# A change to a kernel

A Trainium2 kernel in Tile for eight cores. Each change is traced through the code before it is run; then its result is given, and at the end why.

## The inputs

From the reference program:

~~~python
kernel_name = 'mk_flamingo_gated_d1_seqx_r4_84fd6c'
~~~

The reference program's inputs, by name, type and shape, before any split over the cores:

~~~text
x: bfloat16 [4, 1024, 256]
ctx_768: bfloat16 [4, 77, 192]
g_xattn: bfloat16 [1]
g_ffn: bfloat16 [1]
L0_xattn_ln1_g: bfloat16 [256]
L0_xattn_ln1_b: bfloat16 [256]
L0_xattn_ln2_g: bfloat16 [192]
L0_xattn_ln2_b: bfloat16 [192]
L0_xattn_Wq: bfloat16 [256, 256]
L0_xattn_bq: bfloat16 [256]
L0_xattn_Wk: bfloat16 [192, 256]
L0_xattn_bk: bfloat16 [256]
L0_xattn_Wv: bfloat16 [192, 256]
L0_xattn_bv: bfloat16 [256]
L0_xattn_Wo: bfloat16 [256, 256]
L0_xattn_bo: bfloat16 [256]
L0_ffn_gate_w: bfloat16 [256, 8]
L0_ffn_gate_b: bfloat16 [8]
L0_ffn_w1: bfloat16 [8, 256, 1024]
L0_ffn_b1: bfloat16 [8, 1024]
L0_ffn_w2: bfloat16 [8, 1024, 256]
L0_ffn_b2: bfloat16 [8, 256]
~~~

## The kernel

This version passes the check below.

~~~python
from concourse import bass, mybir
from concourse.libnrt import PhysicalAddress, get_dma_mask_from_physical, logical_to_physical_core_id
F32 = mybir.dt.float32
BF = mybir.dt.bfloat16
F16 = mybir.dt.float16
I32 = mybir.dt.int32
U32 = mybir.dt.uint32
AF = mybir.ActivationFunctionType
ALU = mybir.AluOpType
AX = mybir.AxisListType
ET = mybir.EngineType
EPS = 1e-5
CHIP = 8
ARMS = 256
def input_shard_spec():
    return {
        "x": (("core_a", "core_b"), "hbm", None),
        "ctx_768": (("core_a", "core_b"), None, None),
    }
def kernel(tc, ins, outs):
    nc = tc.nc
    V, S, T, G = nc.vector, nc.scalar, nc.tensor, nc.gpsimd
    out = outs[0]
    ins = {k: v[tuple(slice(None) for _ in v.shape)] for k, v in ins.items()}
    with (
        tc.sbuf_pool(name="const", bufs=1) as cp,
        tc.sbuf_pool(name="work", bufs=2) as wp,
        tc.psum_pool(name="ps", bufs=1) as pp,
        tc.manual_schedule(),
    ):
        def st(shape, dt=BF, name="t"):
            return cp.tile(shape, dt, name=name)
        def pm(shape, dt=F32, tag="m", bufs=2, name="pm"):
            return pp.tile(shape, dt, name=name, tag=tag, bufs=bufs)
        S.preload_act_table_set("natural_log_exp_and_others")
        xa = "L0_xattn_"
        ca = st([128, 8], BF, "ca")
        cb = st([128, 8], BF, "cb")
        gg = st([128, 2], BF, "gg")
        V.memset(ca[:], 0.0)
        def colload(eng, t, i, key, p=128):
            eng.dma_start(out=t[:p, i:i + 2], in_=ins[key].rearrange("(k p) -> p k", p=p))
        def wload(key, p, name):
            w = st([p, 2, 256], BF, name)
            nc.sync.dma_start(out=w[:], in_=ins[xa + key].rearrange("(k p) e -> p k e", p=p))
            return w
        w1, w2 = [None] * 8, [None] * 8
        def load_w1(e):
            w1[e] = st([128, 2, 1024], BF, f"w1_{e}")
            nc.sync.dma_start(out=w1[e][:], in_=ins["L0_ffn_w1"][e].rearrange("(k p) h -> p k h", p=128))
        def load_w2(e):
            w2[e] = st([128, 8, 256], BF, f"w2_{e}")
            nc.sync.dma_start(out=w2[e][:], in_=ins["L0_ffn_w2"][e].rearrange("(c p) d -> p c d", p=128))
        ctx = st([77, 192], BF, "ctx")
        nc.sync.dma_start(out=ctx[:], in_=ins["ctx_768"][0])
        x_sb = [st([128, 2, 256], BF, f"x{h}") for h in range(2)]
        xv = ins["x"][0].rearrange("(h p j) d -> h p j d", h=2, j=2)
        nc.sync.dma_start(out=x_sb[0][:], in_=xv[0])
        colload(nc.sync, ca, 0, xa + "ln2_g", 96)
        wk = wload("Wk", 96, "wk")
        wq = wload("Wq", 128, "wq")
        nc.sync.dma_start(out=x_sb[1][:], in_=xv[1])
        colload(nc.sync, cb, 0, xa + "ln1_g")
        wv = wload("Wv", 96, "wv")
        wo = wload("Wo", 128, "wo")
        colload(nc.sync, cb, 6, xa + "bo")
        bo = st([1, 256], BF, "bo")
        nc.sync.dma_start(out=bo[:], in_=ins[xa + "bo"].unsqueeze(0))
        gw = st([128, 2, 8], BF, "gw")
        nc.sync.dma_start(out=gw[:], in_=ins["L0_ffn_gate_w"].rearrange("(k p) e -> p k e", p=128))
        load_w1(0)
        b1r = st([64, 128], BF, "b1r")
        nc.sync.dma_start(out=b1r[:], in_=ins["L0_ffn_b1"].rearrange("e (c f) -> (e c) f", f=128))
        gbb = st([128, 8], BF, "gbb")
        nc.sync.dma_start(out=gbb[:], in_=ins["L0_ffn_gate_b"].unsqueeze(0).broadcast_to([128, 8]))
        load_w2(0)
        b2 = st([8, 256], BF, "b2")
        nc.sync.dma_start(out=b2[:], in_=ins["L0_ffn_b2"])
        for e in range(1, 8):
            load_w1(e)
            load_w2(e)
        colload(G, ca, 2, xa + "ln2_b", 96)
        io1 = st([128, 256], F16, "io1")
        G.iota(io1[:], pattern=[[1, 256]], base=1, channel_multiplier=0, allow_small_or_imprecise_dtypes=True)
        iop = st([128, 1], F32, "iop")
        G.iota(iop[:], pattern=[[0, 1]], base=1, channel_multiplier=1, allow_small_or_imprecise_dtypes=True)
        colload(G, ca, 4, xa + "bk")
        colload(G, cb, 2, xa + "ln1_b")
        colload(G, cb, 4, xa + "bq")
        colload(G, ca, 6, xa + "bv")
        G.dma_start(out=gg[:, 0:1], in_=ins["g_xattn"].unsqueeze(0).broadcast_to([128, 1]))
        G.dma_start(out=gg[:, 1:2], in_=ins["g_ffn"].unsqueeze(0).broadcast_to([128, 1]))
        io8 = st([128, 2, 2, 8], F32, "io8")
        G.iota(io8[:], pattern=[[0, 2], [0, 2], [1, 8]], base=0, channel_multiplier=0, allow_small_or_imprecise_dtypes=True)
        ones = st([128, 128], BF, "ones")
        V.memset(ones[:], 1.0)
        o256 = st([128, 128], BF, "o256")
        V.memset(o256[:], 1.0 / 256)
        ybank = [pp.tile([128, 512], F32, name=f"yb{i}") for i in range(2)]
        for yb in ybank:
            V.memset(yb[:], 0.0)
        ident = st([128, 128], BF, "ident")
        U = st([128, 128], BF, "U")
        AG = [st([128, 88], BF, f"AG{k}") for k in range(2)]
        VOG = st([77, 264], BF, "VOG")
        tg = st([128, 2], F32, "tg")
        kT = [st([128, 88], BF, f"kT{k}") for k in range(2)]
        vT = [st([128, 77], BF, f"vT{k}") for k in range(2)]
        for k in range(2):
            V.memset(kT[k][:], 0.0)
        bqp = st([128, 2], BF, "bqp")
        eps = st([128, 2], F32, "eps")
        V.memset(eps[:, 0:1], EPS)
        V.memset(eps[:, 1:2], EPS * EPS)
        def rstd(dst, var):
            S.activation(dst, var, AF.Ln, bias=eps[:dst.shape[0], 0:1])
            S.activation(dst, dst, AF.Exp, scale=-0.5)
        H = [dict() for _ in range(2)]
        NV = {}
        def attn(h):
            d = H[h]
            def t(shape, dt, name):
                return st(shape, dt, f"{name}{h}")
            x = x_sb[h]
            mv = t([128, 2, 2], F32, "mvx")
            bb = [t([128, 6], F32, f"bb{j}_") for j in range(2)]
            V.bn_stats(out=bb[0][:], in_=x[:, 0, :])
            yield
            V.bn_stats(out=bb[1][:], in_=x[:, 1, :])
            for j in range(2):
                V.bn_aggr(out=mv[:, j, :], in_=bb[j][:])
            vv = t([128, 2], F32, "vv")
            rs = t([128, 2], F32, "rsx")
            S.activation(vv[:], mv[:, :, 1], AF.Ln, bias=eps[:, 1:2], scale=1.0 + EPS)
            S.activation(rs[:], vv[:], AF.Exp, scale=-0.5)
            sd = t([128, 2], F32, "sdx")
            S.activation(sd[:], vv[:], AF.Exp, scale=0.5)
            yield
            z = t([128, 2, 256], BF, "z")
            for j in range(2):
                (V if h == 0 else G).tensor_scalar(out=z[:, j, :], in0=x[:, j, :], scalar1=mv[:, j, 0:1], scalar2=rs[:, j:j + 1], op0=ALU.subtract, op1=ALU.mult)
            yield
            pt = pm([128, 2, 2, 128], BF) if h == 0 else ybank[0][:, 0:256].bitcast(BF).rearrange("p (a b c) -> p a b c", a=2, b=2)
            for j in range(2):
                for k in range(2):
                    T.transpose(pt[:, k, j, :], z[:, j, k * 128:(k + 1) * 128], ident[:])
            yield
            zT = t([128, 2, 2, 128], BF, "zT")
            V.tensor_copy(out=zT[:], in_=pt[:, :])
            yield
            ps = pm([128, 2, 88], F32) if h == 0 else ybank[1][:, 0:176].rearrange("p (a b) -> p a b", a=2)
            for j in range(2):
                for k in range(2):
                    T.matmul(ps[:, j, 0:85], lhsT=zT[:, k, j, :], rhs=AG[k][:, 0:85], start=(k == 0), stop=False)
                for k in range(2):
                    T.matmul(ps[:, j, 0:85], lhsT=bqp[:, k:k + 1].to_broadcast([128, 128]), rhs=kT[k][:, 0:85], start=False, stop=(k == 1))
            yield
            nm = t([128, 2], F32, "nm")
            V.tensor_reduce(out=nm[:], in_=ps[:, :, 0:77], axis=AX.X, op=ALU.min)
            P = t([128, 2, 77], BF, "P")
            sm = t([128, 2], F32, "sm")
            for j in range(2):
                S.activation(P[:, j, :], ps[:, j, 0:77], AF.Exp, bias=nm[:, j:j + 1], scale=-1.0, accum_out=sm[:, j:j + 1])
            yield
            Pn = t([128, 2, 77], BF, "Pn")
            for j in range(2):
                V.reciprocal(out=sm[:, j:j + 1], in_=sm[:, j:j + 1])
                V.tensor_scalar(out=Pn[:, j, :], in0=P[:, j, :], scalar1=sm[:, j:j + 1], scalar2=None, op0=ALU.mult)
            lgz = t([128, 2, 8], F32, "lgz")
            for j in range(2):
                S.activation(lgz[:, j, :], ps[:, j, 77:85], AF.Copy, scale=sd[:, j:j + 1])
            yield
            pP = pm([128, 2, 128], BF) if h == 0 else ybank[0][:, 256:384].bitcast(BF).rearrange("p (a b) -> p a b", a=2)
            for j in range(2):
                T.transpose(pP[:77, j, :], Pn[:, j, :], ident[:])
            yield
            PT = t([77, 2, 128], BF, "PT")
            (V.tensor_copy if h == 0 else S.copy)(PT[:], pP[:77, :])
            yield
            pos_ = []
            for j in range(2):
                po = pm([128, 264], F32, *(("m", 2) if h == 0 else ("ph", 4)))
                T.matmul(po[:, 0:256], lhsT=ident[:], rhs=x[:, j, :], start=True, stop=False)
                T.matmul(po[:, 0:256], lhsT=PT[:, j, :], rhs=VOG[:, 0:256], start=False, stop=True)
                T.matmul(po[:, 256:264], lhsT=PT[:, j, :], rhs=VOG[:, 256:264], start=True, stop=True)
                pos_.append(po)
            yield
            x2 = t([128, 2, 256], F32, "x2")
            mv2 = t([128, 2, 2], F32, "mv2")
            lg = t([128, 2, 8], F32, "lg")
            bc = [t([128, 6], F32, f"bc{j}_") for j in range(2)]
            for j in range(2):
                V.bn_stats(out=bc[j][:], in_=pos_[j][:, 0:256])
                V.tensor_tensor(out=lg[:, j, :], in0=pos_[j][:, 256:264], in1=lgz[:, j, :], op=ALU.add)
            for j in range(2):
                V.bn_aggr(out=mv2[:, j, :], in_=bc[j][:])
            rs2 = t([128, 2], F32, "rs2")
            rstd(rs2[:], mv2[:, :, 1])
            yield
            nmr = t([128, 2], F32, "nmr")
            xn = t([128, 2, 256], BF, "xn")
            V.scalar_tensor_tensor(out=nmr[:], in0=mv2[:, :, 0], scalar=-1.0, in1=rs2[:], op0=ALU.mult, op1=ALU.mult)
            V.tensor_tensor(out=lg[:], in0=lg[:], in1=rs2[:].unsqueeze(2).to_broadcast([128, 2, 8]), op=ALU.mult)
            V.tensor_tensor(out=lg[:], in0=lg[:], in1=gbb[:].unsqueeze(1).to_broadcast([128, 2, 8]), op=ALU.add)
            for j in range(2):
                S.activation(xn[:, j, :], pos_[j][:, 0:256], AF.Identity, bias=nmr[:, j:j + 1], scale=rs2[:, j:j + 1])
            m8 = t([128, 2, 8], F32, "m8")
            ix = t([128, 2, 8], U32, "ix")
            for j in range(2):
                V.max(out=m8[:, j, :], in_=lg[:, j, :])
            for j in range(2):
                V.max_index(out=ix[:, j, :], in_max=m8[:, j, :], in_values=lg[:, j, :])
            yield
            oh = t([128, 2, 2, 8], F32, "oh")
            V.tensor_tensor(out=oh[:], in0=io8[:], in1=ix[:, :, 0:2].unsqueeze(3).to_broadcast([128, 2, 2, 8]), op=ALU.is_equal)
            sel = t([128, 2, 8], BF, "sel")
            V.tensor_tensor(out=sel[:], in0=oh[:, :, 0, :], in1=oh[:, :, 1, :], op=ALU.add)
            for j in range(2):
                S.copy(x2[:, j, :], pos_[j][:, 0:256])
            yield
            if h == 0:
                NV["pr"] = pm([128, 2, 5, 8], F32, "ph", 4)
                V.memset(NV["pr"][0:1, 1, 4, :], 1.0)
            prt = NV["pr"]
            pr = prt[:, :, 2 * h:2 * h + 2, :]
            T.matmul(pr[:, 1], lhsT=ones[:], rhs=sel[:], start=True, stop=True)
            T.matmul(pr[:, 0], lhsT=U[:], rhs=sel[:], start=True, stop=True)
            yield
            row = t([1, 2, 8], I32, "row")
            lr1 = t([128, 2, 8], F32, "lr1")
            ex = t([128, 2, 8], F32, "ex")
            why = "token counts of one 128-token tile (at least 1), and 1 + their running sums"
            def vload(r, eng):
                return nc.values_load_multi_w_load_instructions(r, engines=[eng], min_val=1, max_val=257, skip_runtime_bounds_check_because=why)[1]
            if h == 1:
                rown = t([1, 8], I32, "rown")
                V.tensor_reduce(out=rown[:], in_=prt[0:1, 1].rearrange("p j e -> p e j"), axis=AX.X, op=ALU.max)
                NV["T"] = vload(rown[:], ET.PE)
                NV["S"] = vload(rown[:], ET.Activation)
            V.tensor_tensor(out=lr1[:], in0=pr[:, 0], in1=sel[:], op=ALU.mult)
            d.update(xn=xn, lr1=lr1, x2=x2)
            V.memset(ex[:], 0.0)
            sx(h, 0, V)
            if h == 1:
                NV["V"] = vload(rown[:], ET.DVE)
                for e in range(3, 8):
                    for k in range(2):
                        sx(k, e, G)
            yield
            for j in range(2):
                V.tensor_tensor_scan(out=ex[:, j, 1:8], data0=ones[:, 0:7], data1=pr[:, 1, j, 0:7], initial=0.0, op0=ALU.mult, op1=ALU.add)
            V.tensor_scalar(out=row[:], in0=ex[0:1], scalar1=1.0, scalar2=None, op0=ALU.add)
            t1 = t([128, 2, 8], F32, "t1")
            V.tensor_tensor(out=t1[:], in0=ex[:], in1=pr[:, 0], op=ALU.add)
            sx(h, 1, V)
            d["ysl"] = [[t([128, 392], BF, f"ysl{j}{dh}_") for dh in range(2)] for j in range(2)]
            yield
            flat = row[:].rearrange("p a e -> p (a e)")
            d["b"] = [vload(flat, ET.DVE), vload(flat, ET.Activation)]
            sx(h, 2, V)
            yield
            t2 = t([128, 2, 2, 8], F32, "t2")
            V.tensor_tensor(out=t2[:], in0=oh[:], in1=t1[:].unsqueeze(2).to_broadcast([128, 2, 2, 8]), op=ALU.mult)
            ge = t([128, 2, 8], F32, "ge")
            V.tensor_tensor(out=ge[:], in0=m8[:], in1=m8[:, :, 0:1].to_broadcast([128, 2, 8]), op=ALU.subtract)
            S.activation(ge[:], ge[:], AF.Exp)
            pos = t([128, 2, 2], F32, "pos")
            V.tensor_reduce(out=pos[:], in_=t2[:], axis=AX.X, op=ALU.add)
            yield
            gs = t([128, 2], F32, "gs")
            V.tensor_reduce(out=gs[:], in_=ge[:], axis=AX.X, op=ALU.add)
            V.reciprocal(out=gs[:], in_=gs[:])
            V.tensor_scalar(out=gs[:], in0=gs[:], scalar1=tg[:, 1:2], scalar2=None, op0=ALU.mult)
            gt = t([128, 2, 2], F32, "gt")
            V.tensor_tensor(out=gt[:], in0=ge[:, :, 0:2], in1=gs[:].unsqueeze(2).to_broadcast([128, 2, 2]), op=ALU.mult)
            yield
            V.tensor_tensor(out=oh[:], in0=oh[:], in1=gt[:].unsqueeze(3).to_broadcast([128, 2, 2, 8]), op=ALU.mult)
            gm = t([128, 2, 8], BF, "gm")
            V.tensor_tensor(out=gm[:], in0=oh[:, :, 0, :], in1=oh[:, :, 1, :], op=ALU.add)
            d["GT"] = []
            d["gT"] = []
            for j in range(2):
                Gm = t([128, 2, 256], BF, f"Gm{j}_")
                for c in range(2):
                    V.tensor_scalar(out=Gm[:, c, :], in0=io1[:], scalar1=pos[:, j, c:c + 1], scalar2=gt[:, j, c:c + 1], op0=ALU.is_equal, op1=ALU.mult)
                    yield
                pGT = pm([128, 3, 128], F32)
                T.matmul(pGT[:8, 2, :], lhsT=gm[:, j, :], rhs=ident[:], start=True, stop=True)
                for sb in range(2):
                    for c in range(2):
                        T.matmul(pGT[:, sb, :], lhsT=Gm[:, c, sb * 128:(sb + 1) * 128], rhs=ident[:], start=(c == 0), stop=(c == 1))
                yield
                GT = t([128, 2, 128], BF, f"GT{j}_")
                S.copy(GT[:], pGT[:, 0:2, :])
                gT = t([8, 128], BF, f"gT{j}_")
                V.tensor_copy(out=gT[:], in_=pGT[:8, 2, :])
                d["GT"].append(GT)
                d["gT"].append(gT)
                yield
        def sx(h, e, eng):
            Sx = st([128, 2, 128], BF, f"Sx{h}_{e}")
            for j in range(2):
                eng.tensor_scalar(out=Sx[:, j, :], in0=io1[:, 0:128], scalar1=H[h]["lr1"][:, j, e:e + 1], scalar2=None, op0=ALU.is_equal)
            H[h][f"S{e}"] = Sx
        bs = st([77, 6], F32, "bs")
        mvc = st([77, 2], F32, "mvc")
        rsc = st([77, 1], F32, "rsc")
        V.bn_stats(out=bs[:], in_=ctx[:])
        V.bn_aggr(out=mvc[:], in_=bs[:])
        rstd(rsc[:], mvc[:, 1:2])
        V.tensor_scalar(out=ident[:], in0=io1[:, 0:128], scalar1=iop[:, 0:1], scalar2=None, op0=ALU.is_equal)
        genA, genB = attn(0), attn(1)
        next(genA)
        zc = st([77, 192], BF, "zc")
        V.tensor_scalar(out=zc[:], in0=ctx[:], scalar1=mvc[:, 0:1], scalar2=rsc[:, 0:1], op0=ALU.subtract, op1=ALU.mult)
        pz = [pm([96, 128], BF) for k in range(2)]
        for k in range(2):
            T.transpose(pz[k][:, :77], zc[:, k * 96:(k + 1) * 96], ident[:77, :77])
        pq = pm([128, 2, 256], BF, "ph", 4)
        for ek in range(2):
            for dk in range(2):
                T.transpose(pq[:, ek, dk * 128:(dk + 1) * 128], wq[:, dk, ek * 128:(ek + 1) * 128], ident[:])
        caf = st([128, 8], F32, "caf")
        V.tensor_copy(out=caf[:, 0:4], in_=ca[:, 0:4])
        next(genA)
        x2T = [st([96, 77], BF, f"x2T{k}") for k in range(2)]
        S.activation(x2T[1][:], pz[1][:, :77], AF.Identity, bias=caf[:96, 3:4], scale=caf[:96, 1:2])
        V.tensor_scalar(out=x2T[0][:], in0=pz[0][:, :77], scalar1=caf[:96, 0:1], scalar2=caf[:96, 2:3], op0=ALU.mult, op1=ALU.add)
        next(genB)
        next(genB)
        def proj(w, tags):
            ps_ = []
            for m in range(2):
                p = pm([128, 77], F32, *tags[m])
                for k in range(2):
                    T.matmul(p[:], lhsT=w[:, k, m * 128:(m + 1) * 128], rhs=x2T[k][:], start=(k == 0), stop=(k == 1))
                ps_.append(p)
            return ps_
        def proj_out(p, dst, bc):
            V.tensor_scalar(out=dst[0][:, 0:77], in0=p[0][:], scalar1=caf[:, bc:bc + 1], scalar2=None, op0=ALU.add)
            S.activation(dst[1][:, 0:77], p[1][:], AF.Identity, bias=caf[:, bc + 1:bc + 2])
        ph_, m_, xg_ = ("ph", 4), ("m", 2), ("ph", 4)
        wqT = st([128, 2, 256], BF, "wqT")
        S.copy(wqT[:], pq[:])
        pk = proj(wk, (ph_, ph_))
        V.tensor_copy(out=caf[:, 4:6], in_=ca[:, 4:6])
        proj_out(pk, kT, 4)
        next(genA)
        next(genB)
        cbf = st([128, 8], F32, "cbf")
        V.tensor_copy(out=cbf[:, 0:6], in_=cb[:, 0:6])
        g1n = st([128, 2], F32, "g1n")
        V.tensor_scalar(out=g1n[:], in0=cbf[:, 0:2], scalar1=-1.0 / 16, scalar2=None, op0=ALU.mult)
        pbq = pm([128, 2], F32)
        for m in range(2):
            for k in range(2):
                T.matmul(pbq[:, m:m + 1], lhsT=wq[:, k, m * 128:(m + 1) * 128], rhs=cb[:, 2 + k:3 + k], start=(k == 0), stop=(k == 1))
        pA = [pm([128, 77], F32, *tg_) for tg_ in (ph_, xg_)]
        for dk in range(2):
            for ek in range(2):
                T.matmul(pA[dk][:], lhsT=wqT[:, ek, dk * 128:(dk + 1) * 128], rhs=kT[ek][:, 0:77], start=(ek == 0), stop=(ek == 1))
        next(genA)
        for k in range(2):
            V.tensor_copy(out=AG[k][:, 77:85], in_=gw[:, k, :])
        bqf = st([128, 2], F32, "bqf")
        V.tensor_add(bqf[:], pbq[:], cbf[:, 4:6])
        V.tensor_scalar(out=bqp[:], in0=bqf[:], scalar1=-1.0 / 16, scalar2=None, op0=ALU.mult)
        V.tensor_scalar(out=AG[0][:, 0:77], in0=pA[0][:], scalar1=g1n[:, 0:1], scalar2=None, op0=ALU.mult)
        S.activation(AG[1][:, 0:77], pA[1][:], AF.Copy, scale=g1n[:, 1:2])
        next(genA)
        pv = proj(wv, (ph_, ph_))
        next(genA)
        next(genB)
        V.tensor_copy(out=caf[:, 6:8], in_=ca[:, 6:8])
        proj_out(pv, vT, 6)
        next(genA)
        next(genB)
        S.activation(tg[:], gg[:], AF.Exp, scale=2.0)
        V.tensor_scalar(out=tg[:], in0=tg[:], scalar1=1.0, scalar2=None, op0=ALU.add)
        V.reciprocal(out=tg[:], in_=tg[:])
        V.tensor_scalar(out=tg[:], in0=tg[:], scalar1=-2.0, scalar2=1.0, op0=ALU.mult, op1=ALU.add)
        bog = st([128, 2], F32, "bog")
        V.tensor_scalar(out=bog[:], in0=cb[:, 6:8], scalar1=tg[:, 0:1], scalar2=None, op0=ALU.mult)
        pVT = pm([128, 2, 128], F32, "ph", 4)
        for dk in range(2):
            for ek in range(2):
                T.matmul(pVT[:, dk, :77], lhsT=wo[:, ek, dk * 128:(dk + 1) * 128], rhs=vT[ek][:], start=(ek == 0), stop=(ek == 1))
        pg = pm([128, 8], F32, "ph", 4)
        for k in range(2):
            T.matmul(pg[:], lhsT=o256[:], rhs=gw[:, k, :], start=(k == 0), stop=(k == 1))
        pVO = pm([128, 256], F32, "ph", 4)
        for ek in range(2):
            T.matmul(pVO[:77, :], lhsT=vT[ek][:], rhs=wo[:, ek, :], start=(ek == 0), stop=False)
        T.matmul(pVO[:77, :], lhsT=ones[0:1, :77], rhs=bo[:], start=False, stop=True)
        next(genB)
        next(genA)
        VOT = st([128, 2, 77], BF, "VOT")
        S.activation(VOG[:, 0:256], pVO[:77, :], AF.Copy, scale=tg[:77, 0:1])
        for dk in range(2):
            S.activation(VOT[:, dk, :], pVT[:, dk, :77], AF.Identity, bias=bog[:, dk:dk + 1], scale=tg[:, 0:1])
        gwm = st([128, 8], F32, "gwm")
        V.tensor_copy(out=gwm[:], in_=pg[:])
        gwc = st([128, 2, 8], BF, "gwc")
        V.tensor_tensor(out=gwc[:], in0=gw[:], in1=gwm[:].unsqueeze(1).to_broadcast([128, 2, 8]), op=ALU.subtract)
        pvg = pm([128, 8], F32, "ph", 4)
        next(genA)
        next(genB)
        next(genA)
        for dk in range(2):
            T.matmul(pvg[:77, :], lhsT=VOT[:, dk, :], rhs=gwc[:, dk, :], start=(dk == 0), stop=(dk == 1))
        V.tensor_copy(out=VOG[:, 256:264], in_=pvg[:77, :])
        next(genA)
        next(genB)
        next(genA)
        next(genB)
        next(genB)
        next(genB)
        V.tensor_scalar(out=U[:], in0=io1[:, 0:128], scalar1=iop[:, 0:1], scalar2=None, op0=ALU.is_ge)
        next(genA)
        next(genA)
        next(genB)
        next(genA)
        next(genB)
        pb1 = pm([128, 64], BF, "m", 2)
        T.transpose(pb1[:], b1r[:], ident[:64, :64])
        b1c = st([128, 64], F32, "b1c")
        next(genB)
        S.copy(b1c[:], pb1[:])
        next(genA)
        next(genB)
        next(genB)
        next(genA)
        next(genB)
        gens = [genA, genB]
        cycle = [0]
        def pump(n=1):
            for _ in range(n):
                while gens:
                    k = cycle[0] % len(gens)
                    try:
                        next(gens[k])
                        cycle[0] += 1
                        break
                    except StopIteration:
                        gens.pop(k)
        TILES = {"A": (0, 1), "B": (2, 3), "AB": (0, 1, 2, 3)}
        order = [("AB", e) for e in range(6)] + [(g, e) for g in "AB" for e in (6, 7)]
        N = len(order)
        state = [dict() for _ in order]
        cr = {}
        for k, eng in (("T", T), ("S", S), ("V", V)):
            cr[k] = [eng.to_reg(v) for v in (1, 128, 2, 4)]
        def shp(k, n, m):
            one, c128, two, four = cr[k]
            dim1 = {1: (one, one), 2: (c128, two), 4: (c128, four)}[m]
            return [(one, n), dim1, (one, one), (one, one)]
        def shapes(s):
            ss = [q for q in (s, s + 1) if q < N]
            T.move_shape([T.shape_register(2 * q + i) for q in ss for i in range(2)], [shp("T", NV["T"][order[q][1]], (1, len(TILES[order[q][0]]))[i]) for q in ss for i in range(2)])
            for k, eng in (("S", S), ("V", V)):
                eng.move_shape([eng.shape_register(q) for q in ss], [shp(k, NV[k][order[q][1]], len(TILES[order[q][0]])) for q in ss])
        def gather(s):
            g, e = order[s]
            tiles = TILES[g]
            if s % 2 == 0:
                shapes(s)
            q = state[s]
            p1, q["p"] = T.shape_register(2 * s), T.shape_register(2 * s + 1)
            q["a"], q["v"] = S.shape_register(s), V.shape_register(s)
            xgT = wp.tile([128, 2, 512], BF, name="xgT")
            for dh in range(2):
                xg = pm([128, 4, 128], F32, "ph", 4, name="xg")
                for k, i in enumerate(tiles):
                    d, j = H[i // 2], i % 2
                    T.matmul(xg[:, k, :].shape_from_register(p1), lhsT=d["xn"][:, j, dh * 128:(dh + 1) * 128], rhs=d[f"S{e}"][:, j, :].shape_from_register(p1), start=True, stop=True)
                src = xg[:].rearrange("p b c -> p (b c)")
                if dh == 0:
                    V.tensor_copy(xgT[:, dh, :].shape_from_register(q["v"]), src.shape_from_register(q["v"]))
                else:
                    S.activation(xgT[:, dh, :].shape_from_register(q["a"]), src.shape_from_register(q["a"]), AF.Copy)
            q["xgT"] = xgT
            q["hT"] = wp.tile([128, 8, 512], BF, name="hT")
        def up(s, c):
            e = order[s][1]
            q = state[s]
            hT = q["hT"]
            ph = pm([128, 512], F32, "ph", 4, name="ph")
            for k in range(2):
                T.matmul(ph[:].shape_from_register(q["p"]), lhsT=w1[e][:, k, c * 128:(c + 1) * 128], rhs=q["xgT"][:, k, :].shape_from_register(q["p"]), start=(k == 0), stop=(k == 1))
            bias = b1c[:, e * 8 + c:e * 8 + c + 1]
            if c % 2:
                S.activation(hT[:, c, :].shape_from_register(q["a"]), ph[:].shape_from_register(q["a"]), AF.Relu, bias=bias)
            else:
                V.tensor_scalar(out=hT[:, c, :].shape_from_register(q["v"]), in0=ph[:].shape_from_register(q["v"]), scalar1=bias, scalar2=0.0, op0=ALU.add, op1=ALU.max)
        def down(s, i):
            e = order[s][1]
            q = state[s]
            for m in (2 * i, 2 * i + 1):
                dh, c = m // 8, m % 8
                T.matmul(ybank[dh][:].shape_from_register(q["p"]), lhsT=w2[e][:, c, dh * 128:(dh + 1) * 128], rhs=q["hT"][:, c, :].shape_from_register(q["p"]), start=(c == 0), stop=(c == 7))
        def keep(s, dh):
            g, e = order[s]
            for k, i in enumerate(TILES[g]):
                d, j = H[i // 2], i % 2
                (V.tensor_copy if dh == 0 else S.copy)(d["ysl"][j][dh][:, bass.ds(d["b"][dh][j * 8 + e], 128)], ybank[dh][:, k * 128:(k + 1) * 128])
        def combine(h):
            d = H[h]
            o = st([128, 2, 256], BF, f"o{h}")
            d["o"] = o
            po = []
            for j in range(2):
                po.append(pm([128, 256], F32))
                T.matmul(po[j][:], lhsT=d["gT"][j][:], rhs=b2[:], start=True, stop=False)
            yield
            py = [pm([128, 2, 256], BF, "ph", 4) for sb in range(2)]
            yt = [wp.tile([128, 2, 256], BF, name=f"yt{sb}") for sb in range(2)]
            for sb in range(2):
                for j in range(2):
                    for dh in range(2):
                        T.transpose(py[sb][:, j, dh * 128:(dh + 1) * 128], d["ysl"][j][dh][:, 1 + sb * 128:1 + (sb + 1) * 128], ident[:])
                (V.tensor_copy if sb == 0 else S.copy)(yt[sb][:], py[sb][:])
            yield
            for j in range(2):
                for sb in range(2):
                    T.matmul(po[j][:], lhsT=d["GT"][j][:, sb, :], rhs=yt[sb][:, j, :], start=False, stop=(sb == 1))
            yield
            for j in range(2):
                V.tensor_tensor(out=o[:, j, :], in0=po[j][:], in1=d["x2"][:, j, :], op=ALU.add)
            emit(h)
        def emit(h):
            o = H[h]["o"][:].rearrange("p j d -> p (j d)")
            ev = every[h]
            ov = out[:, :, :].rearrange("b (h2 h p j) d -> h p (b h2) (j d)", h2=2, h=2, j=2)[h]
            recv = cc.sems[h]
            for arm in tc.SwitchCoreId([ET.Pool, ET.SP], n=ARMS):
                rank = arm.logical % CHIP
                first = arm.logical - rank
                phys = [logical_to_physical_core_id(first + r, arm.node_id_4, trn_type="TRN2") for r in range(CHIP)]
                masks = [get_dma_mask_from_physical(p, phys[0]) for p in phys]
                if rank == 0:
                    if h == 0:
                        cc.wait_entry_barrier(synchronizes=[e[:] for e in every])
                    cc.wait_inc(recv, sum(m.bit_count() for m in masks[1:]), acquire=[ev[:]])
                    nc.sync.dma_start(out=ov[:, 0], in_=o)
                    nc.sync.dma_start(out=ov[:, 1:], in_=ev[:])
                else:
                    to = PhysicalAddress.from_phys(phys[0])
                    cc.remote_dma(ev[:, rank - 1, :], o, remote_sem=recv, pid=to.pnc, routing_id=to.rid, dma_engine_mask=masks[rank])
        every = [st([128, CHIP - 1, 512], BF, f"every{h}") for h in range(2)]
        ccm = tc.collective(replica_groups=[list(range(CHIP))], shared_outs=[e[:] for e in every], sems=2)
        cc = ccm.__enter__()
        gather(0)
        for s in range(-1, N + 1):
            for c in range(8):
                if s + 1 < N:
                    up(s + 1, c)
                if 0 <= s < N:
                    down(s, c)
                if c == 1 and 0 <= s - 1:
                    keep(s - 1, 1)
                if c == 5 and 0 <= s < N:
                    keep(s, 0)
                if c == 3 and s + 2 < N:
                    gather(s + 2)
                if s < N - 3:
                    if c in (1, 4, 7):
                        pump()
                elif s == N - 3:
                    if c == 0:
                        pump(100)
                        gens.append(combine(0))
                    if c == 6:
                        pump()
                elif s == N - 2:
                    if c == 1:
                        pump()
                    if c in (4, 6):
                        pump()
                elif s == N - 1:
                    if c == 0:
                        pump(100)
                        gens.append(combine(1))
                        pump()
        pump(100)
        ccm.__exit__(None, None, None)
~~~

## The check

Each version is built for the chip and then run in the instruction-level simulator with its race detector on. The run must end, and the outputs must be finite and agree with the reference within bounds. A version can fail by a data race, a semaphore race, a deadlock, NaN or inf, wrong values, a read of memory that it has not written, or a refusal by the build. The simulator fills memory that was never written with NaN and refuses most reads of bytes that still belong to an earlier tile. Tile gives a tile its slot at its first write; tiles of one tag take their slots in the order in which the code first writes them, while other ready work may be reordered; a deadlock over slots is found when the kernel is built. The race detector takes semaphore waits and drains, with what follows from them, as order. Queue order serves between TensorE's matmuls and transposes, except in the row-tile case below; on another engine it does not order a compute instruction's write after an earlier compute instruction's read, whatever the distance. It also counts as data races, when nothing orders them, two engines on one PSUM bank and 32-partition quadrant, reads included; two matmuls from different row tiles of one tiling mode into one bank and quadrant; and two Pool instructions in which different Q7 cores both read or both write the same 16 partitions, the cores being counted from each operand's start partition. A wait on an engine's compute instruction covers its earlier compute instructions. Most reads of SBUF or PSUM bytes last written under another tensor's name are refused, padding included.

## Change 1, to the kernel above

~~~diff
--- before.py
+++ after.py
@@ -259,44 +259,59 @@
             d["b"] = [vload(flat, ET.DVE), vload(flat, ET.Activation)]
             sx(h, 2, V)
             yield
+            ng = t([128, 2], F32, "ng")
+            ge = t([128, 2, 8], F32, "ge")
+            gs = t([128, 2], F32, "gs")
+            S.activation(ng[:], m8[:, :, 0], AF.Copy, scale=-1.0)
+            for j in range(2):
+                S.activation(ge[:, j, :], m8[:, j, :], AF.Exp, bias=ng[:, j:j + 1], accum_out=gs[:, j:j + 1])
+            d.update(ge=ge, gs=gs, t1=t1, oh=oh)
+            yield
+        def weights(h):
+            d = H[h]
+            def t(shape, dt, name):
+                return st(shape, dt, f"{name}{h}")
+            oh = d["oh"]
             t2 = t([128, 2, 2, 8], F32, "t2")
-            V.tensor_tensor(out=t2[:], in0=oh[:], in1=t1[:].unsqueeze(2).to_broadcast([128, 2, 2, 8]), op=ALU.mult)
-            ge = t([128, 2, 8], F32, "ge")
-            V.tensor_tensor(out=ge[:], in0=m8[:], in1=m8[:, :, 0:1].to_broadcast([128, 2, 8]), op=ALU.subtract)
-            S.activation(ge[:], ge[:], AF.Exp)
+            G.tensor_tensor(out=t2[:], in0=oh[:], in1=d["t1"][:].unsqueeze(2).to_broadcast([128, 2, 2, 8]), op=ALU.mult)
             pos = t([128, 2, 2], F32, "pos")
-            V.tensor_reduce(out=pos[:], in_=t2[:], axis=AX.X, op=ALU.add)
-            yield
-            gs = t([128, 2], F32, "gs")
-            V.tensor_reduce(out=gs[:], in_=ge[:], axis=AX.X, op=ALU.add)
-            V.reciprocal(out=gs[:], in_=gs[:])
-            V.tensor_scalar(out=gs[:], in0=gs[:], scalar1=tg[:, 1:2], scalar2=None, op0=ALU.mult)
+            for w in (4, 2):
+                G.tensor_tensor(out=t2[:, :, :, 0:w], in0=t2[:, :, :, 0:w], in1=t2[:, :, :, w:2 * w], op=ALU.add)
+            G.tensor_tensor(out=pos[:], in0=t2[:, :, :, 0], in1=t2[:, :, :, 1], op=ALU.add)
             gt = t([128, 2, 2], F32, "gt")
-            V.tensor_tensor(out=gt[:], in0=ge[:, :, 0:2], in1=gs[:].unsqueeze(2).to_broadcast([128, 2, 2]), op=ALU.mult)
-            yield
-            V.tensor_tensor(out=oh[:], in0=oh[:], in1=gt[:].unsqueeze(3).to_broadcast([128, 2, 2, 8]), op=ALU.mult)
-            gm = t([128, 2, 8], BF, "gm")
-            V.tensor_tensor(out=gm[:], in0=oh[:, :, 0, :], in1=oh[:, :, 1, :], op=ALU.add)
-            d["GT"] = []
-            d["gT"] = []
+            for j in range(2):
+                G.tensor_scalar(out=gt[:, j, :], in0=d["ge"][:, j, 0:2], scalar1=d["gs"][:, j:j + 1], scalar2=tg[:, 1:2], op0=ALU.divide, op1=ALU.mult)
+            d["Gm"] = []
             for j in range(2):
                 Gm = t([128, 2, 256], BF, f"Gm{j}_")
                 for c in range(2):
-                    V.tensor_scalar(out=Gm[:, c, :], in0=io1[:], scalar1=pos[:, j, c:c + 1], scalar2=gt[:, j, c:c + 1], op0=ALU.is_equal, op1=ALU.mult)
-                    yield
-                pGT = pm([128, 3, 128], F32)
-                T.matmul(pGT[:8, 2, :], lhsT=gm[:, j, :], rhs=ident[:], start=True, stop=True)
+                    G.tensor_scalar(out=Gm[:, c, :], in0=io1[:], scalar1=pos[:, j, c:c + 1], scalar2=gt[:, j, c:c + 1], op0=ALU.is_equal, op1=ALU.mult)
+                d["Gm"].append(Gm)
+            G.tensor_tensor(out=t2[:], in0=oh[:], in1=gt[:].unsqueeze(3).to_broadcast([128, 2, 2, 8]), op=ALU.mult)
+            gm = t([128, 2, 8], BF, "gm")
+            G.tensor_tensor(out=gm[:], in0=t2[:, :, 0, :], in1=t2[:, :, 1, :], op=ALU.add)
+            d["gm"] = gm
+        def flip(h):
+            d = H[h]
+            d["GT"] = []
+            for j in range(2):
+                pGT = pm([128, 2, 128], F32)
                 for sb in range(2):
                     for c in range(2):
-                        T.matmul(pGT[:, sb, :], lhsT=Gm[:, c, sb * 128:(sb + 1) * 128], rhs=ident[:], start=(c == 0), stop=(c == 1))
+                        T.matmul(pGT[:, sb, :], lhsT=d["Gm"][j][:, c, sb * 128:(sb + 1) * 128], rhs=ident[:], start=(c == 0), stop=(c == 1))
                 yield
-                GT = t([128, 2, 128], BF, f"GT{j}_")
-                S.copy(GT[:], pGT[:, 0:2, :])
-                gT = t([8, 128], BF, f"gT{j}_")
-                V.tensor_copy(out=gT[:], in_=pGT[:8, 2, :])
+                GT = st([128, 2, 128], BF, f"GT{h}{j}_")
+                S.copy(GT[:], pGT[:])
                 d["GT"].append(GT)
-                d["gT"].append(gT)
                 yield
+            pgT = pm([8, 2, 128], F32)
+            for j in range(2):
+                T.matmul(pgT[:, j, :], lhsT=d["gm"][:, j, :], rhs=ident[:], start=True, stop=True)
+            yield
+            gT = st([8, 2, 128], BF, f"gT{h}")
+            S.copy(gT[:], pgT[:])
+            d["gT"] = [gT[:, j, :] for j in range(2)]
+            yield
         def sx(h, e, eng):
             Sx = st([128, 2, 128], BF, f"Sx{h}_{e}")
             for j in range(2):
@@ -510,7 +525,7 @@
             po = []
             for j in range(2):
                 po.append(pm([128, 256], F32))
-                T.matmul(po[j][:], lhsT=d["gT"][j][:], rhs=b2[:], start=True, stop=False)
+                T.matmul(po[j][:], lhsT=d["gT"][j], rhs=b2[:], start=True, stop=False)
             yield
             py = [pm([128, 2, 256], BF, "ph", 4) for sb in range(2)]
             yt = [wp.tile([128, 2, 256], BF, name=f"yt{sb}") for sb in range(2)]
@@ -558,23 +573,31 @@
                     down(s, c)
                 if c == 1 and 0 <= s - 1:
                     keep(s - 1, 1)
-                if c == 5 and 0 <= s < N:
-                    keep(s, 0)
-                if c == 3 and s + 2 < N:
-                    gather(s + 2)
-                if s < N - 3:
-                    if c in (1, 4, 7):
-                        pump()
-                elif s == N - 3:
+                if c == 3:
+                    if 0 <= s < N:
+                        keep(s, 0)
+                    if s + 2 < N:
+                        gather(s + 2)
+                if s == -1 and c % 2:
+                    pump()
+                if s == 0 and c == 0:
+                    pump(100)
+                    weights(0)
+                    weights(1)
+                if s in (N - 6, N - 5) and c == 0:
+                    gens.append(flip(s - N + 6))
+                if s in (N - 6, N - 5) and c in (2, 4, 6):
+                    pump()
+                if s in (N - 5, N - 4) and c in (1, 3, 5):
+                    pump()
+                if s == N - 3:
                     if c == 0:
                         pump(100)
                         gens.append(combine(0))
                     if c == 6:
                         pump()
                 elif s == N - 2:
-                    if c == 1:
-                        pump()
-                    if c in (4, 6):
+                    if c in (1, 4, 6):
                         pump()
                 elif s == N - 1:
                     if c == 0:
~~~

### Trace

**Step 1. Hunks in order.**
- H1, tail of `attn`: the DVE subtract, sum, reciprocal and gate chain goes. In its place come `ng`, `ge`, `gs` on ScalarE (SBUF, F32, per h), a `d.update`, and one yield.
- H1, `weights(h)`: plain function on Pool over `t2`, `pos`, `gt`, `Gm`, `gm`, all SBUF.
- H1, `flip(h)`: generator over PSUM tag "m" (`pGT` [128,2,128], `pgT` [8,2,128]), copied out by ScalarE into `GT{h}{j}` and `gT{h}`.
- H2, `combine`: `d["gT"][j]` is now an AP, so its `[:]` is dropped.
- H3, main loop: `keep(s, 0)` moves from c == 5 to c == 3, and the pump schedule is new.

**Step 2. Where the generators stand at loop entry.** In the prologue `next(genA)` runs 17 times and `next(genB)` runs 17 times. Segment 15 ends after the `pr` matmuls, 16 after `sx(h, 0, V)`, 17 after `sx(h, 1, V)` and `ysl`, 18 after `d["b"]` and `sx(h, 2, V)`, and 19 is the new tail. `gather(0)` needs `S0` and the `NV` counts, both present after segment 16.

**Step 3. Pumps at s = -1.** N = 10. `if s == -1 and c % 2: pump()` fires at c = 1, 3, 5, 7, running A18, B18, A19, B19, so `cycle[0]` is 4. `gather(1)` at c = 3 needs `S1`, set in segment 17. At s = 0, c = 0, `pump(100)` meets StopIteration from both and empties `gens`. `weights(0)` and `weights(1)` then find `ge`, `gs`, `t1`, `oh`. `gather(2)` at s = 0, c = 3 reads `S2` from segment 18, and `S3` to `S7` came in segment 16 of h = 1. Names and writers are all in place.

**Step 4. Is `keep(s, 0)` too early at c = 3?** `down(s, i)` covers m = 2i, 2i+1 with `dh, c = m // 8, m % 8`. For i = 0..3, m runs 0..7, all dh = 0, and m = 7 has `stop=(c == 7)`. The body calls `down(s, c)` before the keep, so `ybank[0]` is finished in code order by then. `down(s, 4)` writes `ybank[1]`, the other bank. `ybank[0]` is next written by `down(s+1, 0)`, later in the code, and Tile puts the wait there. First trip, s = 0: `d["b"][0]` dates from segment 18. Last trip, s = 9: `keep(9, 0)` at c = 3 and `keep(9, 1)` at s = 10, c = 1. Expert order into `ysl` on DVE is unchanged, so each later expert still overwrites the earlier tail.

**Step 5. New ScalarE code.** `ng` is -m8[:, :, 0], and `V.max` puts the maximum in column 0. `Exp` with `bias=ng[:, j:j + 1]` gives exp(m8 - max), and `accum_out` sums eight values per row into `gs`. ScalarE computes func(scale*in + bias) and has an accumulator output along the free dim, as the ScalarE page of the Trainium skill says. All eight logits appear in `m8`, so `gs` is the same denominator. Both columns of `ng` are written before either Exp. `Copy` with a scale and `Exp` already run in this kernel.

**Step 6. Pool arithmetic.** `t2` = oh * t1. With w = 4, columns 0:4 gain 4:8; with w = 2, 0:2 gain 2:4; `pos` adds columns 0 and 1. That sums all eight. Output and `in0` are the same addresses, so in-place is elementwise. `gt` = ge / gs * tg, equal to the old ge * (1/gs * tg) up to rounding; both pointer scalars are F32. `Gm` keeps its operands, `io1` F16 and `pos`, `gt` F32, now on Pool, where `sx` already uses `is_equal` on `io1`. `oh` is no longer overwritten; the product goes to `t2`, and `gm` adds its two choices into BF as before.

**Step 7. Is Pool allowed these operands?** The Trainium skill's GPSIMD page bars PSUM. `oh`, `t1`, `ge`, `gs`, `tg`, `io1`, `pos`, `gt`, `t2`, `Gm`, `gm` all come from `st`, which is SBUF. The widest pattern is [128,2,2,8], three free dims. For `ALU.divide` on Pool the skill does not say; no printed line refuses it, so it stays a residual risk.

**Step 8. Pool hazards.** Can the second write of `t2` pass its earlier readers? The `pos` instruction reads `t2`, and `Gm` reads `pos`, so the wait for `pos` covers that read and the tree before it; Tile also tracks the WAR itself. The w = 2 add reads what the w = 4 add wrote, hence a wait there too. Every operand starts at partition 0, so each Q7 core keeps its own 16 partitions.

**Step 9. `flip` run by hand.** It has six yields. Pumps: three at s = 4 (c 2,4,6), six at s = 5, three at s = 6 (c 1,3,5), twelve in total.
- s = 4: f0 matmul j0, copy j0, matmul j1; cycle 7.
- s = 5: c1 f1 matmul j0; c2 f0 copy j1; c3 f1 copy j0; c4 f0 `pgT`; c5 f1 matmul j1; c6 f0 copy `gT`; cycle 13.
- s = 6: c1 f1 copy j1; c3 f0 ends, is popped, and f1 does `pgT`; c5 f1 copy.

At most two "m" tiles are open with `bufs=2`, and every reuse comes after a release earlier in the code. No slot cycle forms. `pump(100)` at s = 7, c = 0 retires f1 before `combine(0)` takes both "m" slots.

**Step 10. PSUM content.** In `pGT`, sb = 0 completes both c before the sb = 1 start clears bits, and a start clears bits rather than data, as the PSUM page of the Trainium skill states. `pgT` uses two single matmuls on disjoint columns. The copies read only written bytes: 2x128 columns on 128 partitions, and on 8.

**Step 11. `combine`.** `gT[:, j, :]` is [8,128] at partition 0, against `b2` [8,256]. At s = 8, c = 1, `keep(7, 1)` precedes the pump that transposes `ysl` of h = 0. Pumps at c 1, 4, 6 equal the old set. `combine(1)` starts after `pump(100)` at s = 9. New tile names `ng0`, `GT00`, `gT0` collide with no other.

**Step 12. Weighing.** No fault was followed to a failure. The riskiest new access is the earlier `keep(s, 0)`, closed by `dh, c = m // 8, m % 8` with `down(s, c)` ahead of it. The remaining doubt is the Pool divide. The version is expected to pass.

Verdict before the run: it passes the check (chance of passing: 84 in 100).

### Result

The version was refused by the build.

~~~text
AssertionError: tensor_scalar on nc.gpsimd: op0=divide and op1=mult must each be one of bypass, add, subtract, mult, max, min, is_equal, is_gt, is_ge, is_le, is_lt, the Pool engine's TENSOR_SCALAR op set (neuron-cc: NCC_IXCG966 "Instruction engine check failed (Pool)"; a bit-vector op pair is a Vector-engine-only form there, NCC_IBIR766). not_equal and the bit-vector ops run on nc.vector.tensor_scalar; divide, pow, mod and abs_max on neither engine's tensor_scalar
~~~

## Trying a fix

The build refuses a `tensor_scalar` on `nc.gpsimd` with `op0=divide` and `op1=mult`. In `weights(h)` that is the `gt` line, `G.tensor_scalar(... op0=ALU.divide, op1=ALU.mult)`, added by the change and left by step 7 only as a doubt. `mult` is in the message's Pool op set; `divide` is not, and the message says it is on neither engine's `tensor_scalar`, so moving the line to `V` would not help. The other Pool `tensor_scalar` calls use `is_equal`, `mult` and `subtract`, all in the set. A repair can supply 1/`gs` before `gt` and multiply by it. `V.reciprocal` is already used in place on `sm`, so one such call on `gs` for each half serves, while the rest of the chain stays on Pool and ScalarE.

~~~diff
--- before.py
+++ after.py
@@ -280,6 +280,7 @@
             G.tensor_tensor(out=pos[:], in0=t2[:, :, :, 0], in1=t2[:, :, :, 1], op=ALU.add)
             gt = t([128, 2, 2], F32, "gt")
-            for j in range(2):
-                G.tensor_scalar(out=gt[:, j, :], in0=d["ge"][:, j, 0:2], scalar1=d["gs"][:, j:j + 1], scalar2=tg[:, 1:2], op0=ALU.divide, op1=ALU.mult)
+            V.reciprocal(out=d["gs"][:], in_=d["gs"][:])
+            for j in range(2):
+                G.tensor_scalar(out=gt[:, j, :], in0=d["ge"][:, j, 0:2], scalar1=d["gs"][:, j:j + 1], scalar2=tg[:, 1:2], op0=ALU.mult, op1=ALU.mult)
             d["Gm"] = []
             for j in range(2):
~~~

`gt` becomes `ge` * (1/`gs`) * `tg`, the old value up to rounding, with two `mult` ops that the message lists for Pool. The reciprocal works in place on F32 in SBUF, after both accumulations in code order and before the Pool reads; Tile places both waits. No tile is added, so space and slots stay as they were. What remains is a second refusal or race in the Pool chain that this build error hid, which seems unlikely. Chance of passing: 86 in 100.

The patched version passed the check.

The run confirms that the build accepts the Pool `tensor_scalar` with two `mult` ops and that outputs stay within the bounds; nothing was run on a chip. The patch cures the fault. It gives up one small part of the change: a VectorE `reciprocal` per half returns. An inverse by `Ln` and `Exp` on ScalarE, as in `rstd`, would be another place, untested.

## Why change 1 failed

The rule that decides the case comes from the build's message: both ops of a Pool `tensor_scalar` have to belong to the engine's listed set, and `divide` is outside it. Before the change these lines were safe because they asked for no divide: `V.reciprocal(out=gs[:], in_=gs[:])` formed the inverse, and multiplications did the rest.

On a chip. The build refuses this version, so no program exists and nothing reaches a chip.

The trace in hindsight. Step 7 is where it went wrong. It saw `ALU.divide` on Pool and closed with "no printed line refuses it, so it stays a residual risk". The lack of a known refusal was weighed as near permission. Step 6 checked the same line only for its arithmetic and dtypes, and step 12 ranked the earlier `keep(s, 0)` above it.

The printed code gave a warning though not the rule: no other instruction uses `ALU.divide`, and every division except by the norms' deviations, whose inverse comes from `Ln` and `Exp`, is a `V.reciprocal` followed by a multiply, including the very lines that the diff removed. That made this op the least supported of the change.

Step 2's counts hold.

To carry over. When a change moves a `tensor_scalar` to Pool or gives one a new op, check each ALU op against that instruction's allowed set: by the message `divide` runs on neither Pool's nor VectorE's `tensor_scalar`, while a VectorE reciprocal followed by a Pool multiply builds.
